# A change to a kernel

A Trainium2 kernel in raw Bass. Each change is traced through the code before it is run; then its result is given, and at the end why.

## The inputs

From the reference program:

~~~python
kernel_name = 'mk_gnn_preln_d4_gnn_r16_d17e28'
~~~

The reference program's inputs, by name, type and shape:

~~~text
x: float32 [6250, 128]
src: int32 [200000]
dst: int32 [200000]
edge_type_8: int32 [200000]
node_type_4: int32 [6250]
L0_gnn_W_k: float32 [4, 128, 128]
L0_gnn_W_q: float32 [4, 128, 128]
L0_gnn_W_v: float32 [4, 128, 128]
L0_gnn_W_pre: float32 [4, 128, 128]
L0_gnn_W_a: float32 [4, 128, 128]
L0_gnn_rel_att: float32 [4, 8, 32, 32]
L0_gnn_rel_msg: float32 [4, 8, 32, 32]
L0_gnn_rel_pri: float32 [4, 8]
L0_gnn_skip: float32 [4]
L1_gnn_ln1_g: float32 [128]
L1_gnn_ln1_b: float32 [128]
L1_gnn_W: float32 [128, 128]
L1_gnn_att_src: float32 [4, 32]
L1_gnn_att_dst: float32 [4, 32]
L1_gnn_gat_b: float32 [128]
L1_gnn_ln2_g: float32 [128]
L1_gnn_ln2_b: float32 [128]
L1_gnn_w1: float32 [128, 256]
L1_gnn_b1: float32 [256]
L1_gnn_w2: float32 [256, 128]
L1_gnn_b2: float32 [128]
L2_gnn_weight: float32 [128, 128]
L2_gnn_bias: float32 [128]
L3_gnn_Wq: float32 [128, 128]
L3_gnn_Wk: float32 [128, 128]
L3_gnn_Wv: float32 [128, 128]
L3_gnn_Wo: float32 [128, 128]
L3_gnn_bo: float32 [128]
L3_gnn_W1: float32 [256, 128]
L3_gnn_b1: float32 [256]
L3_gnn_W2: float32 [128, 256]
L3_gnn_b2: float32 [128]
L3_gnn_bn1_w: float32 [128]
L3_gnn_bn1_b: float32 [128]
L3_gnn_bn2_w: float32 [128]
L3_gnn_bn2_b: float32 [128]
~~~

## The kernel

This version passes the check below. Parts that the changes do not touch are left out, as marked.

~~~python
from contextlib import ExitStack, contextmanager
import numpy as np
import concourse.bass as bass
from concourse import mybir
ALU = mybir.AluOpType
ACT = mybir.ActivationFunctionType
AX = mybir.AxisListType
F32 = mybir.dt.float32
BF16 = mybir.dt.bfloat16
I32 = mybir.dt.int32
U16 = mybir.dt.uint16
P = 128
N = 6250
NT = -(-N // P)
NP = NT * P
TAIL = N - (NT - 1) * P
# ... lines 17 to 25 left out
D = 128
# ... lines 27 to 29 left out
LN_EPS = 1e-5
LAM = 0.3
SLOPE = 0.2
def bcast(ap, shape):
    return ap.unsqueeze(len(ap.shape)).broadcast_to(shape)
class Phase:
    def __init__(self, nc, name, ctx):
        self.nc, self.name, self.ctx, self.sems = nc, name, ctx, []
    def sb(self, name, shape, dt=F32):
        return self.ctx.enter_context(self.nc.sbuf_tensor(f"{self.name}_{name}", shape, dt))
    def ps(self, name, shape, dt=F32):
        return self.ctx.enter_context(self.nc.psum_tensor(f"{self.name}_{name}", shape, dt))
    def sem(self, name):
        self.sems.append(self.nc.alloc_semaphore(f"{self.name}_{name}"))
        return self.sems[-1]
@contextmanager
def phase(nc, name):
    with ExitStack() as ctx:
        p = Phase(nc, name, ctx)
        yield p
    nc.clear_and_free_semaphores(p.sems)
    nc.all_engine_barrier()
class Chain:
    def __init__(self, eng, sem):
        self.eng, self.sem, self.n = eng, sem, 0
# ... lines 55 to 65 left out
def known(t, least):
    return not isinstance(t, int) or t >= least
# ... lines 68 to 77 left out
class LayerNorm:
    def __init__(self, p, x, out, square, relu, gamma=None, beta=None):
        self.x, self.out, self.square, self.relu, self.gamma, self.beta = x, out, square, relu, gamma, beta
        self.mean, self.var, self.rstd = (p.sb(n, [P, NT]) for n in ("mean", "var", "rstd"))
        self.centred, self.squared, self.var_ready, self.std_ready, self.steps, self.done = (
            p.sem(n) for n in ("ln_centred", "ln_squared", "ln_var", "ln_std", "ln_steps", "ln_done"))
    def vector(self, nc, dve):
        link = Chain(dve, self.steps)
# ... lines 86 to 97 left out
        if self.gamma is not None:
# ... lines 99 to 101 left out
            last = nc.vector.tensor_tensor(self.out, self.out, self.beta.unsqueeze(1).broadcast_to(rows), ALU.add)
# ... lines 103 to 114 left out
        vis, tv, bv, shift = (p.sb(n, [VP, VC]) for n in ("vis", "tv", "bv", "shift"))
        tvi, bvi, turn, slot, due = (p.sb(n, [VP, VC], I32) for n in ("tvi", "bvi", "turn", "slot", "due"))
# ... lines 117 to 131 left out
        loaded, edges_in, rows_ready, spread, steps, plan_ready, idx_made, idx_turned, idx_taken, lines_out, lines_in = (
            p.sem(n) for n in ("loaded", "edges_in", "rows_ready", "spread", "steps", "plan_ready", "idx_made", "idx_turned", "idx_taken", "lines_out",
                              "lines_in"))
        gathered = [p.sem(f"gathered{k}") for k in range(VC)]
        made, stored, turned, taken = (p.sem(n) for n in ("made", "stored", "turned", "taken"))
# ... lines 137 to 164 left out
            def _(pool):
                pool.wait_ge(plan_ready, 1)
                for k in range(VC):
                    pool.indirect_dma_start(dst_g[:, k, :], None, edge["dst"],
                                            bass.IndirectOffsetOnAxis(ap=tvi[:, k:k + 1], axis=0)).then_inc(gathered[k], 16)
# ... lines 170 to 180 left out
                            mm = nc.tensor.transpose(ps[:, g, :], rows[:, k, g * P:(g + 1) * P], c["ident"][0:GP, 0:GP])
# ... lines 182 to 188 left out
                            mm = nc.tensor.transpose(ps[:, g, :], rows[:, k % 2, g * P:(g + 1) * P], c["ident"][0:VP, 0:VP])
# ... lines 190 to 308 left out
    return eng.bass.s_assert_within(value, 0, most, skip_runtime_bounds_check_because="plan_visits writes slots and blocks in their range")
# ... lines 310 to 366 left out
def softmax_pass(nc, name, c, dram, res, table, idx, width, dot, acc, q, hist=None, spare=None):
# ... lines 368 to 370 left out
        rows = p.sb("rows", [P, SLOTS, G * width])
# ... lines 372 to 416 left out
            def _(sp):
                if hist is not None:
                    sp.dma_start(source[:], idx.rearrange("p g t -> p (g t)")).then_inc(source_in, 16)
                supply(sp, idx, idx_r, idx_in, rows_ready)
            @block.gpsimd
            def _(pool):
                fetch(nc, pool, res, rows, table, width, idx_r, idx_in, rows_in, rows_ready, wv_done, slot_free)
# ... lines 424 to 434 left out
                    nc.tensor.transpose(ps_turn[:, 0:P], logit[:, r, :], c["ident"]).then_inc(turn_done, 1)
                def turn_back(w, r):
                    pe.wait_ge(run_done, w + 1)
                    nc.tensor.transpose(ps_turn[:, P:2 * P], run[:], c["ident"]).then_inc(back_done, 1)
# ... lines 439 to 780 left out
        rows = p.sb("rows", [P, SLOTS, G * aw])
# ... lines 782 to 797 left out
            def _(sp):
                sp.dma_start(local[:], dram["local"]).then_inc(local_in, 16)
                supply(sp, idx, idx_r, idx_in, rows_ready)
            @block.gpsimd
            def _(pool):
                fetch(nc, pool, res, rows, table, aw, idx_r, idx_in, rows_in, rows_ready, sum_done, slot_free)
# ... lines 804 to 843 left out
    width = 2 * D
    with phase(nc, name) as p:
        rows = p.sb("rows", [P, SLOTS, G * width])
# ... lines 847 to 866 left out
            def _(sp):
                supply(sp, idx, idx_r, idx_in, rows_ready)
            @block.gpsimd
            def _(pool):
                fetch(nc, pool, res, rows, table, width, idx_r, idx_in, rows_in, rows_ready, wv_done, slot_free)
# ... lines 872 to 992 left out
    def __init__(self, p, nc, c, x, typed=None, tag=""):
# ... lines 994 to 996 left out
        self.rows = p.sb(tag + "turned_rows", [P, 2, self.n, P])
        self.ps = [p.ps(f"{tag}ps_turned{k}", [P, T, P]) for k in range(2)]
        self.staged, self.turned, self.copied, self.made = (
            p.sem(tag + n) for n in ("staged", "turned", "copied", "made"))
# ... lines 1001 to 1016 left out
    def turn(self, pe, t, s):
        self.ahead(self.turn_tile, pe, t, s)
    def copy(self, act, t, s):
        self.ahead(self.copy_tile, act, t, s)
# ... lines 1021 to 1025 left out
            mm = self.nc.tensor.transpose(self.ps[s][:, y, :], self.staged_rows[:, s, y, :], self.c["ident"])
# ... lines 1027 to 1037 left out
            def _(dve):
                ln.vector(nc, dve)
            @block.scalar
            def _(act):
                ln.scalar(nc, act)
def tile(x, t):
    return x[:, bass.ds(t, 1), :].rearrange("p t d -> p (t d)")
def row_of(ap):
    return ap.rearrange("(o d) -> o d", o=1).broadcast_to([P, ap.shape[0]])
# ... lines 1047 to 1054 left out
        tr = TurnedRows(p, nc, c, h, typed)
        ps_kv, ps_qp = p.ps("ps_kv", [P, 2, 256]), p.ps("ps_qp", [P, 2, 256])
        ps_rel = [p.ps(f"ps_rel{j}", [P, 4, D]) for j in range(4)]
        loaded, zeroed, scaled, rel_in, steps, kv_made, kv_copied, rel_made, rel_k, rel_v, q_taken, pre_taken = (
            p.sem(n) for n in ("loaded", "zeroed", "scaled", "rel_in", "steps", "kv_made", "kv_copied", "rel_made",
                               "rel_k", "rel_v", "q_taken", "pre_taken"))
        stored = [p.sem("stored0"), p.sem("stored1")]
# ... lines 1062 to 1085 left out
            def _(pool):
                node_tiles(pool, lambda t, s, turn: tr.stage(pool, t, s))
# ... lines 1088 to 1152 left out
def typed_output(nc, c, w, x, h, typed, acc, mix, dram):
    with phase(nc, "l0post") as p:
# ... lines 1155 to 1158 left out
        tr = TurnedRows(p, nc, c, mix, typed)
        ps_out = p.ps("ps_out", [P, 2, 512])
        loaded, x_back, steps, negated, gated, mixed, done = (
            p.sem(n) for n in ("loaded", "x_back", "steps", "negated", "gated", "mixed", "done"))
        acc4 = acc.rearrange("p (t h w) -> p t h w", h=4, w=33)
        with nc.Block() as block:
            @block.sync
            def _(sp):
                sp.dma_start(wa[:], w["L0_gnn_W_a"].rearrange("t i o -> i t o")).then_inc(loaded, 16)
                sp.dma_start(skip[:], row_of(w["L0_gnn_skip"])).then_inc(loaded, 16)
                sp.dma_start(mix, dram["pre"]).then_inc(loaded, 16)
                sp.dma_start(x, w["x"]).then_inc(x_back, 16)
            @block.scalar
            def _(act):
                act.wait_ge(negated, 1)
                nc.scalar.activation(skip[:], skip[:], ACT.Exp, scale=-1.0).then_inc(gated, 1)
                node_tiles(act, lambda t, s, turn: tr.copy(act, t, s))
            @block.gpsimd
            def _(pool):
                pool.wait_ge(mixed, 1)
                node_tiles(pool, lambda t, s, turn: tr.stage(pool, t, s))
            @block.tensor
            def _(pe):
                def body(t, s, turn):
# ... lines 1183 to 1186 left out
                    for y in range(T):
                        mm = nc.tensor.matmul(ps_out[:, s, 0:D], tr.rows[:, s, y, :], wa[:, y, :], start=y == 0, stop=y == T - 1)
# ... lines 1189 to 1212 left out
                def body(t, s, turn):
                    dve.wait_ge(tr.made, t + 1)
                    nc.vector.scalar_tensor_tensor(tile(x, t), ps_out[:, s, 0:D], alpha[:, bass.ds(t, 1)], tile(x, t),
                                                   ALU.mult, ALU.add).then_inc(done, 1)
                node_tiles(dve, body)
def gat_tables(nc, c, w, g, acc, own, ad, dram):
    with phase(nc, "l1pre") as p:
        wt = p.sb("wt", [P, D])
        att = p.sb("att", [P, 2, D])
        part = p.sb("part", [P, NT, D])
        a_sum = p.sb("a_sum", [P, NT, 4])
        tr = TurnedRows(p, nc, c, g)
        ps_out = p.ps("ps_out", [P, 2, 512])
        loaded, steps, done, table_ready, table_out = (p.sem(n) for n in ("loaded", "steps", "done", "table_ready", "table_out"))
        acc4 = acc.rearrange("p (t h w) -> p t h w", h=4, w=33)
        with nc.Block() as block:
# ... lines 1229 to 1237 left out
            def _(act):
                node_tiles(act, lambda t, s, turn: tr.copy(act, t, s))
            @block.gpsimd
            def _(pool):
                node_tiles(pool, lambda t, s, turn: tr.stage(pool, t, s))
# ... lines 1243 to 1253 left out
            def _(dve):
                link = Chain(dve, steps)
                def body(t, s, turn):
                    dve.wait_ge(tr.made, t + 1)
                    nc.vector.tensor_scalar(acc[:, bass.ds(t * 132, 132)].rearrange("p (h w) -> p h w", w=33)[:, :, 0:32],
                                            ps_out[:, s, 0:D].rearrange("p (h f) -> p h f", f=32), 1.0, None, ALU.mult).then_inc(done, 1)
# ... lines 1260 to 1263 left out
                for i, out in ((0, acc4[:, :, :, 32]), (1, a_sum[:])):
                    for hh in range(4):
                        ins = nc.vector.tensor_tensor(rows4[:, :, hh, :], acc4[:, :, hh, 0:32],
# ... lines 1267 to 1279 left out
def gat_output(nc, c, w, h, acc, g, top, own, dram):
    with phase(nc, "l1post") as p:
        bias = p.sb("bias", [P, D])
        selves = p.sb("selves", [P, NT, 132])
        both, shares = p.sb("both", [P, NT, 4]), p.sb("shares", [P, 2, NT, 4])
        loaded, steps, selves_in, gaps_done, shares_done = (p.sem(n) for n in ("loaded", "steps", "selves_in", "gaps_done", "shares_done"))
        acc4, selves4 = acc.rearrange("p (t h w) -> p t h w", h=4, w=33), selves[:].rearrange("p t (h w) -> p t h w", w=33)
# ... lines 1287 to 1289 left out
            def _(sp):
                sp.dma_start(selves[:], dram["gat"].rearrange("(t p) f -> p t f", p=P)).then_inc(selves_in, 16)
                sp.dma_start(bias[:], row_of(w["L1_gnn_gat_b"])).then_inc(loaded, 16)
            @block.scalar
            def _(act):
                act.wait_ge(gaps_done, 2)
                nc.scalar.activation(shares[:], shares[:], ACT.Exp).then_inc(shares_done, 1)
# ... lines 1297 to 1314 left out
def feed_forward(nc, name, c, w1, b1, w2, b2, func, x, into):
    with phase(nc, name) as p:
        w1s, w2s = p.sb("w1s", [P, 2 * D]), p.sb("w2s", [P, 2, D])
        b1s, b2s = p.sb("b1s", [P, 2]), p.sb("b2s", [P, D])
        hidden = p.sb("hidden", [P, 2, 2, P])
        tr = TurnedRows(p, nc, c, x)
        ps_hid, ps_out = p.ps("ps_hid", [P, 2, 2, 256]), p.ps("ps_out", [P, 2, 512])
        loaded, hid_done, out_made, done, biased = (p.sem(n) for n in ("loaded", "hid_done", "out_made", "done", "biased"))
        with nc.Block() as block:
            @block.sync
            def _(sp):
                sp.dma_start(w1s[:], w1).then_inc(loaded, 16)
                sp.dma_start(w2s[:], w2.rearrange("(c k) o -> k c o", c=2)).then_inc(loaded, 16)
                sp.dma_start(b1s[:], b1).then_inc(loaded, 16)
                sp.dma_start(b2s[:], row_of(b2)).then_inc(loaded, 16)
            @block.gpsimd
            def _(pool):
                node_tiles(pool, lambda t, s, turn: tr.stage(pool, t, s))
            @block.tensor
            def _(pe):
                pe.wait_ge(loaded, 64)
                def body(t, s, turn):
                    tr.turn(pe, t, s)
                    pe.wait_ge(tr.copied, t + 1)
                    if known(t, 2):
                        pe.wait_ge(hid_done, t - 1)
                    for j in range(2):
                        mm = nc.tensor.matmul(ps_hid[:, s, j, 0:P], w1s[:, j * D:(j + 1) * D], tr.rows[:, s, 0, :], start=True, stop=True)
                    mm.then_inc(tr.made, 1)
                    if known(t, 1):
                        second(t - 1, 1 - s)
                def second(t, s):
                    pe.wait_ge(hid_done, t + 1)
                    if not isinstance(t, int) or t >= 1:
                        pe.wait_ge(done, t)
                    for j in range(2):
                        mm = nc.tensor.matmul(ps_out[:, s, 0:D], hidden[:, s, j, :], w2s[:, j, :], start=j == 0, stop=j == 1)
                    mm.then_inc(out_made, 1)
# ... lines 1353 to 1355 left out
            def _(act):
                act.wait_ge(loaded, 64)
                def body(t, s, turn):
                    tr.copy(act, t, s)
                    act.wait_ge(tr.made, t + 1)
                    if known(t, 2):
                        act.wait_ge(out_made, t - 1)
                    for j in range(2):
                        ins = nc.scalar.activation(hidden[:, s, j, :], ps_hid[:, s, j, 0:P], func, bias=b1s[:, j:j + 1])
                    ins.then_inc(hid_done, 1)
                node_tiles(act, body)
            @block.vector
            def _(dve):
                dve.wait_ge(loaded, 64)
                nc.vector.tensor_tensor(into, into, b2s[:].unsqueeze(1).broadcast_to([P, NT, D]), ALU.add).then_inc(biased, 1)
                dve.wait_ge(biased, 1)
                def body(t, s, turn):
                    dve.wait_ge(out_made, t + 1)
                    nc.vector.tensor_tensor(tile(into, t), tile(into, t), ps_out[:, s, 0:D], ALU.add).then_inc(done, 1)
                node_tiles(dve, body)
def conv_table(nc, h, out_deg, part, dram):
    with phase(nc, "l2pre") as p:
        steps, clipped, rooted, ready, stored = (p.sem(n) for n in ("steps", "clipped", "rooted", "ready", "stored"))
        with nc.Block() as block:
            @block.scalar
            def _(act):
                act.wait_ge(clipped, 1)
                nc.scalar.activation(out_deg, out_deg, ACT.Sqrt).then_inc(rooted, 1)
            @block.vector
            def _(dve):
                link = Chain(dve, steps)
                nc.vector.tensor_scalar(out_deg, out_deg, 1.0, None, ALU.max).then_inc(clipped, 1)
                dve.wait_ge(rooted, 1)
                link(nc.vector.reciprocal(out_deg, out_deg))
                nc.vector.memset(part[:, :, D:D + 1], 1.0)
                nc.vector.tensor_tensor(part[:, :, 0:D], h, bcast(out_deg, [P, NT, D]), ALU.mult).then_inc(ready, 1)
            @block.sync
            def _(sp):
# ... lines 1394 to 1580 stand in the diff
        "feat": nc.dram_tensor("visit_features", (NV, 5, GE), BF16).ap(),
        "idx_typed": nc.dram_tensor("typed_sources", (P, NGP, G), I32).ap(),
        "local": nc.dram_tensor("visit_locals", (P, NV * G), BF16).ap(),
        "idx_src": nc.dram_tensor("sources", (P, NGP, G), I32).ap(),
        "flag": nc.dram_tensor("visit_flags", (NV, G * 4, P), BF16).ap(),
        "kv_typed": nc.dram_tensor("kv_typed", (NT, P, R * 2 * D), F32).ap(),
        "pre": nc.dram_tensor("pre_rows", (P, NT, D), F32).ap(),
        "gat": nc.dram_tensor("gat_rows", (NP, 132), F32).ap(),
        "conv": nc.dram_tensor("conv_rows", (NP, D + 1), F32).ap(),
        "kv": nc.dram_tensor("kv_rows", (NT, P, 2 * D), F32).ap(),
    }
    with ExitStack() as ctx:
        def sb(name, shape, dt=F32):
            return ctx.enter_context(nc.sbuf_tensor(name, shape, dt))
        x = sb("x", [P, NT, D])
        top, own, out_deg = sb("top", [P, NT * 4]), sb("own", [P, NT * 4]), sb("out_deg", [P, NT])
        a_dst = sb("a_dst", [P, NT * 12], BF16)
        typed, kinds = sb("typed", [P, NT, T]), sb("kinds", [P, NT], I32)
        ident, ones, ones_last = sb("ident", [P, P]), sb("ones", [P, P]), sb("ones_last", [P, P])
        col_f, col_feat = sb("col_f", [5, P]), sb("col_feat", [5, P], BF16)
        iota_f, iota_bf = sb("iota_f", [P, P]), sb("iota_bf", [P, P], BF16)
        res = {
            "seat": sb("seat_rows", [P, (NV + AHEAD) * 4], U16), "top": top,
# ... lines 1604 to 1607 left out
        with phase(nc, "load") as p:
            loaded, steps = p.sem("loaded"), p.sem("steps")
            with nc.Block() as block:
                @block.sync
                def _(sp):
                    sp.dma_start(x[:], w["x"]).then_inc(loaded, 16)
                    sp.dma_start(kinds[:], w["node_type_4"]).then_inc(loaded, 16)
                    sp.dma_start(ident[:], consts["ident"]).then_inc(loaded, 16)
                    sp.dma_start(col_f[:], consts["col_feat"]).then_inc(loaded, 16)
                    sp.dma_start(iota_f[:], consts["iota"].broadcast_to([P, P])).then_inc(loaded, 16)
                    sp.dma_start(ones_last[:], consts["ones_last"]).then_inc(loaded, 16)
# ... lines 1619 to 1632 left out
        sums = sb("sums", [P, NT * 136])
        square = sums[:, 0:NT * D].rearrange("p (t d) -> p t d", d=D)
        def clear_sums():
            with phase(nc, "clear%d" % len(cleared)) as p:
                cleared.append(1)
                with nc.Block() as block:
                    @block.vector
                    def _(dve):
                        nc.vector.memset(sums[:], 0.0).then_inc(p.sem("zeroed"), 1)
        cleared = []
        norm_phase(nc, "ln0", x[:], h[:], square, relu=True)
        typed_tables(nc, c, w, h[:], typed[:], q[:], dram)
        clear_sums()
        q2 = q[:].rearrange("p t d -> p (t d)")
        softmax_pass(nc, "edges0", c, dram, res, dram["kv_typed"].rearrange("t p (r f) -> (t p r) f", r=R), dram["idx_typed"],
                     2 * D, True, sums[:, 0:NT * 132], q2, spare=x[:].rearrange("p t d -> p (t d)")[:, 0:WIDE * GE].bitcast(BF16))
        typed_output(nc, c, w, x[:], h[:], typed[:], sums[:, 0:NT * 132], q[:], dram)
        norm_phase(nc, "ln1", x[:], h[:], square, relu=True)
        for_rows(nc, "ln1g", w["L1_gnn_ln1_g"], w["L1_gnn_ln1_b"], h[:], q[:], square)
        gat_tables(nc, c, w, q[:], sums[:, 0:NT * 132], own[:], a_dst[:], dram)
        softmax_pass(nc, "edges1", c, dram, res, dram["gat"], dram["idx_src"], 132, False, sums[:, 0:NT * 132],
                     a_dst[:], hist=out_deg[:], spare=q2[:, 0:WIDE * GE].bitcast(BF16))
        gat_output(nc, c, w, h[:], sums[:, 0:NT * 132], q[:], top[:], own[:], dram)
        for_rows(nc, "ln2g", w["L1_gnn_ln2_g"], w["L1_gnn_ln2_b"], q[:], h[:], square, add=x[:])
        feed_forward(nc, "ffn1", c, w["L1_gnn_w1"], w["L1_gnn_b1"], w["L1_gnn_w2"], w["L1_gnn_b2"], ACT.Gelu, h[:], x[:])
        norm_phase(nc, "ln2", x[:], h[:], square, relu=True)
        conv = sums[:, 0:NT * (D + 1)]
        conv3 = conv.rearrange("p (t f) -> p t f", t=NT)
# ... lines 1661 to 1689 stand in the diff
        ln = LayerNorm(p, x, out, square, False, g[:], b[:])
        loaded = p.sem("loaded")
        with nc.Block() as block:
            @block.sync
            def _(sp):
                sp.dma_start(g[:], row_of(gamma)).then_inc(loaded, 16)
                sp.dma_start(b[:], row_of(beta)).then_inc(loaded, 16)
            @block.vector
            def _(dve):
                dve.wait_ge(loaded, 32)
                ln.vector(nc, dve)
                if add is not None:
                    nc.vector.tensor_tensor(add, add, x, ALU.add).then_inc(p.sem("added"), 1)
            @block.scalar
            def _(act):
                ln.scalar(nc, act)
def kernel(**inputs):
    import concourse.bacc as _bacc
    from concourse.bass_utils import run_bass_kernel_spmd as _run
    arrays = {k: np.ascontiguousarray(v) for k, v in inputs.items()}
    def nodes(a, fill=0):
        pad = np.full((NP - N,) + a.shape[1:], fill, a.dtype)
        return np.ascontiguousarray(np.concatenate([a, pad]).reshape((NT, P) + a.shape[1:]).swapaxes(0, 1))
# ... lines 1713 to 1743 left out
~~~

## The check

Each version is built for the chip and then run in the instruction-level simulator with its race detector on. The run must end, and the outputs must be finite and agree with the reference within bounds. A version can fail by a data race, a semaphore race, a deadlock, NaN or inf, wrong values, a read of memory that it has not written, or a refusal by the build. The simulator fills memory that was never written with NaN and refuses most reads of bytes that still belong to an earlier tile.

## Change 1, to the kernel above

~~~diff
--- before.py
+++ after.py
@@ -1394,187 +1394,301 @@
                 sp.wait_ge(ready, 1)
                 sp.dma_start(dram["conv"].rearrange("(t p) f -> p t f", p=P), part).then_inc(stored, 16)
                 sp.wait_ge(stored, 16)
-def conv_output(nc, c, w, x, acc, g):
-    with phase(nc, "l2post") as p:
-        wt, bias, deg = p.sb("wt", [P, D]), p.sb("bias", [P, D]), p.sb("deg", [P, NT])
-        tr = TurnedRows(p, nc, c, acc[:, :, 0:D])
-        ps_out = p.ps("ps_out", [P, 2, 512])
-        loaded, steps, clipped, rooted, done = (p.sem(n) for n in ("loaded", "steps", "clipped", "rooted", "done"))
+CH = 7
+SETS = NT // CH
+COLS = 4 * P
+LOTS = -(-NP // COLS)
+def column_of(ap):
+    return ap.rearrange("(d o) -> d o", o=1)
+class TileNorm:
+    def __init__(self, p, tag):
+        self.stats, self.mv = p.sb(tag + "stats", [P, NT, 6]), p.sb(tag + "mv", [P, NT, 2])
+        self.rstd, self.shift = p.sb(tag + "rstd", [P, NT]), p.sb(tag + "shift", [P, NT])
+        self.counted, self.joined, self.raised, self.rooted, self.turned_over, self.ready = (
+            p.sem(tag + n) for n in ("counted", "joined", "raised", "rooted", "turned_over", "ready"))
+    def count(self, nc, rows, t):
+        nc.vector.bn_stats(self.stats[:, t, :], rows).then_inc(self.counted, 1)
+    def close(self, nc, dve, t):
+        if t % CH < CH - 1:
+            return
+        k, few = t // CH, slice(t + 1 - CH, t + 1)
+        dve.wait_ge(self.counted, t + 1)
+        for u in range(t + 1 - CH, t + 1):
+            ins = nc.vector.bn_aggr(self.mv[:, u, :], self.stats[:, u, :])
+        ins.then_inc(self.joined, 1)
+        dve.wait_ge(self.joined, k + 1)
+        nc.vector.tensor_scalar(self.rstd[:, few], self.mv[:, few, 1], LN_EPS, None, ALU.add).then_inc(self.raised, 1)
+    def root(self, nc, act, t):
+        if t % CH < CH - 1:
+            return
+        k, few = t // CH, slice(t + 1 - CH, t + 1)
+        act.wait_ge(self.raised, k + 1)
+        nc.scalar.activation(self.rstd[:, few], self.rstd[:, few], ACT.Sqrt).then_inc(self.rooted, 1)
+    def settle(self, nc, dve, t):
+        if t % CH < CH - 1:
+            return
+        k, few = t // CH, slice(t + 1 - CH, t + 1)
+        dve.wait_ge(self.rooted, k + 1)
+        nc.vector.reciprocal(self.rstd[:, few], self.rstd[:, few]).then_inc(self.turned_over, 1)
+        dve.wait_ge(self.turned_over, k + 1)
+        nc.vector.scalar_tensor_tensor(self.shift[:, few], self.mv[:, few, 0], -1.0, self.rstd[:, few],
+                                       ALU.mult, ALU.mult).then_inc(self.ready, 1)
+def in_turn(count, *works):
+    for i in range(count + max(late for late, _ in works)):
+        for late, work in works:
+            if 0 <= i - late < count:
+                work(i - late)
+def attention_inputs(nc, c, w, x, sums, h, q, dram):
+    with phase(nc, "l3pre") as p:
+        wt, bias, wqkv = p.sb("wt", [P, D]), p.sb("bias", [P, D]), p.sb("wqkv", [P, 3, D])
+        deg = p.sb("deg", [P, NT])
+        turned, out, normed = p.sb("turned", [P, 2, D]), p.sb("out", [P, 2, D]), p.sb("normed", [P, 2, D])
+        kv = p.sb("kv", [P, 2, CH, 2 * D])
+        norm = TileNorm(p, "ln3_")
+        ps_turned, ps_out, ps_flat, ps_qkv = ([p.ps(f"{n}{j}", [P, 512]) for j in range(2)] for n in ("ps_turned", "ps_out", "ps_flat", "ps_qkv"))
+        acc = sums[:, 0:NT * (D + 1)].rearrange("p (t f) -> p t f", t=NT)
+        piece = NT * 136 // SETS
+        (loaded, clipped, rooted, scaled, turn_done, turn_copied, out_made, out_taken, x_done, norm_done, flat_done, flat_copied,
+         qkv_made, q_taken, kv_taken, stored, cleared) = (p.sem(n) for n in (
+             "loaded", "clipped", "rooted", "scaled", "turn_done", "turn_copied", "out_made", "out_taken", "x_done", "norm_done",
+             "flat_done", "flat_copied", "qkv_made", "q_taken", "kv_taken", "stored", "cleared"))
+        lag = 12
         with nc.Block() as block:
             @block.sync
             def _(sp):
                 sp.dma_start(wt[:], w["L2_gnn_weight"]).then_inc(loaded, 16)
                 sp.dma_start(bias[:], row_of(w["L2_gnn_bias"])).then_inc(loaded, 16)
+                for i, name in enumerate(("L3_gnn_Wq", "L3_gnn_Wk", "L3_gnn_Wv")):
+                    sp.dma_start(wqkv[:, i, :], w[name]).then_inc(loaded, 16)
+                for k in range(SETS):
+                    sp.wait_ge(kv_taken, (k + 1) * CH)
+                    sp.dma_start(dram["kv"][k * CH:(k + 1) * CH].rearrange("t p f -> p t f"), kv[:, k % 2]).then_inc(stored, 16)
+                sp.wait_ge(stored, 16 * SETS)
+            @block.gpsimd
+            def _(pool):
+                pool.wait_ge(clipped, 1)
+                for k in range(SETS):
+                    pool.wait_ge(turn_done, min(NT, -(-piece * (k + 1) // (D + 1))))
+                    nc.gpsimd.memset(sums[:, piece * k:piece * (k + 1)], 0.0).then_inc(cleared, 1)
+            @block.tensor
+            def _(pe):
+                pe.wait_ge(loaded, 80)
+                def turn_sums(t):
+                    if t >= 2:
+                        pe.wait_ge(turn_copied, t - 1)
+                    nc.tensor.transpose(ps_turned[t % 2][:, 0:P], acc[:, t, 0:D], c["ident"]).then_inc(turn_done, 1)
+                def convolve(t):
+                    pe.wait_ge(turn_copied, t + 1)
+                    if t >= 2:
+                        pe.wait_ge(out_taken, t - 1)
+                    nc.tensor.matmul(ps_out[t % 2][:, 0:D], turned[:, t % 2], wt[:], start=True, stop=True).then_inc(out_made, 1)
+                def turn_rows(t):
+                    pe.wait_ge(norm_done, t + 1)
+                    if t >= 2:
+                        pe.wait_ge(flat_copied, t - 1)
+                    nc.tensor.transpose(ps_flat[t % 2][:, 0:P], normed[:, t % 2], c["ident"]).then_inc(flat_done, 1)
+                def project(t):
+                    pe.wait_ge(flat_copied, t + 1)
+                    if t >= 2:
+                        pe.wait_ge(q_taken, t - 1)
+                    nc.tensor.matmul(ps_qkv[t % 2][:, 0:3 * D], h[:, t, :], wqkv[:], start=True, stop=True).then_inc(qkv_made, 1)
+                in_turn(NT, (0, turn_sums), (1, convolve), (lag, turn_rows), (lag + 2, project))
             @block.scalar
             def _(act):
                 act.wait_ge(clipped, 1)
                 nc.scalar.activation(deg[:], deg[:], ACT.Sqrt).then_inc(rooted, 1)
-                node_tiles(act, lambda t, s, turn: tr.copy(act, t, s))
-            @block.gpsimd
-            def _(pool):
-                node_tiles(pool, lambda t, s, turn: tr.stage(pool, t, s))
-            @block.tensor
-            def _(pe):
-                pe.wait_ge(loaded, 32)
-                def body(t, s, turn):
-                    tr.turn(pe, t, s)
-                    pe.wait_ge(tr.copied, t + 1)
-                    if known(t, 2):
-                        pe.wait_ge(done, t - 1)
-                    nc.tensor.matmul(ps_out[:, s, 0:D], tr.rows[:, s, 0, :], wt[:], start=True, stop=True).then_inc(tr.made, 1)
-                node_tiles(pe, body)
+                def copy_turned(t):
+                    act.wait_ge(turn_done, t + 1)
+                    if t >= 2:
+                        act.wait_ge(out_made, t - 1)
+                    nc.scalar.activation(turned[:, t % 2], ps_turned[t % 2][:, 0:P], ACT.Copy).then_inc(turn_copied, 1)
+                def normalise(t):
+                    act.wait_ge(norm.ready, t // CH + 1)
+                    if t >= 2:
+                        act.wait_ge(flat_done, t - 1)
+                    nc.scalar.activation(normed[:, t % 2], x[:, t, :], ACT.Relu, bias=norm.shift[:, t:t + 1],
+                                         scale=norm.rstd[:, t:t + 1]).then_inc(norm_done, 1)
+                def copy_flat(t):
+                    act.wait_ge(flat_done, t + 1)
+                    nc.scalar.activation(h[:, t, :], ps_flat[t % 2][:, 0:P], ACT.Copy).then_inc(flat_copied, 1)
+                def take_q(t):
+                    act.wait_ge(kv_taken, t + 1)
+                    nc.scalar.activation(q[:, t, :], ps_qkv[t % 2][:, 0:D], ACT.Copy, scale=0.25).then_inc(q_taken, 1)
+                in_turn(NT, (0, copy_turned), (4, lambda t: norm.root(nc, act, t)), (lag, normalise), (lag + 1, copy_flat), (lag + 4, take_q))
             @block.vector
             def _(dve):
-                link = Chain(dve, steps)
                 nc.vector.tensor_scalar(deg[:], acc[:, :, D], 1.0, None, ALU.max).then_inc(clipped, 1)
                 dve.wait_ge(rooted, 1)
-                link(nc.vector.reciprocal(deg[:], deg[:]))
-                dve.wait_ge(loaded, 32)
-                def body(t, s, turn):
-                    dve.wait_ge(tr.made, t + 1)
-                    nc.vector.scalar_tensor_tensor(tile(g, t), ps_out[:, s, 0:D], deg[:, bass.ds(t, 1)], bias[:],
-                                                   ALU.mult, ALU.add).then_inc(done, 1)
-                node_tiles(dve, body)
-                dve.wait_ge(done, NT)
-                link(nc.vector.tensor_scalar(g, g, 0.0, None, ALU.max))
-                link(nc.vector.tensor_tensor(x, x, g, ALU.add))
-def attention_tables(nc, c, w, h, q, dram):
-    with phase(nc, "l3pre") as p:
-        wt = p.sb("wt", [P, 3, D])
-        kv = p.sb("kv", [P, 2, 2 * D])
-        tr = TurnedRows(p, nc, c, h)
-        ps_out = [p.ps("ps_out0", [P, 512]), p.ps("ps_out1", [P, 512])]
-        loaded, q_taken, kv_taken = (p.sem(n) for n in ("loaded", "q_taken", "kv_taken"))
-        stored = [p.sem("stored0"), p.sem("stored1")]
+                nc.vector.reciprocal(deg[:], deg[:]).then_inc(scaled, 1)
+                dve.wait_ge(scaled, 1)
+                dve.wait_ge(loaded, 80)
+                def scale_out(t):
+                    dve.wait_ge(out_made, t + 1)
+                    if t >= 2:
+                        dve.wait_ge(x_done, t - 1)
+                    nc.vector.scalar_tensor_tensor(out[:, t % 2], ps_out[t % 2][:, 0:D], deg[:, t:t + 1], bias[:],
+                                                   ALU.mult, ALU.add).then_inc(out_taken, 1)
+                def add_out(t):
+                    dve.wait_ge(out_taken, t + 1)
+                    nc.vector.scalar_tensor_tensor(x[:, t, :], out[:, t % 2], 0.0, x[:, t, :], ALU.max, ALU.add).then_inc(x_done, 1)
+                def count(t):
+                    dve.wait_ge(x_done, t + 1)
+                    norm.count(nc, x[:, t, :], t)
+                def take_kv(t):
+                    dve.wait_ge(qkv_made, t + 1)
+                    if t % CH == 0 and t >= 2 * CH:
+                        dve.wait_ge(stored, 16 * (t // CH - 1))
+                    nc.vector.tensor_copy(kv[:, t // CH % 2, t % CH, :], ps_qkv[t % 2][:, D:3 * D]).then_inc(kv_taken, 1)
+                in_turn(NT, (2, scale_out), (3, count), (5, lambda t: norm.settle(nc, dve, t)), (lag + 3, take_kv), (2, add_out),
+                        (4, lambda t: norm.close(nc, dve, t)))
+def finish_layers(nc, c, w, h, sums, y, x, out):
+    with phase(nc, "l3post") as p:
+        wo, w1, w2 = p.sb("wo", [P, D]), p.sb("w1", [P, 2 * D]), p.sb("w2", [P, 2, D])
+        b1, cols = p.sb("b1", [P, 2]), p.sb("cols", [P, 6])
+        mix, turned = p.sb("mix", [P, 2, 4, D]), p.sb("turned", [P, 2, COLS])
+        hidden = p.sb("hidden", [P, 2, 2, COLS])
+        stats, mv = p.sb("stats", [P, 2, LOTS, 6]), p.sb("mv", [P, 2, 2])
+        std, scale, shift = p.sb("std", [P, 2]), p.sb("scale", [P, 2]), p.sb("shift", [P, 2])
+        ps_turned, ps_out = [p.ps(f"ps_turned{j}", [P, COLS]) for j in range(2)], [p.ps(f"ps_out{j}", [P, COLS]) for j in range(2)]
+        ps_hid = [[p.ps(f"ps_hid{j}{i}", [P, COLS]) for i in range(2)] for j in range(2)]
+        bo, b2, bn_w, bn_b = cols[:, 0:1], cols[:, 1:2], cols[:, 2:4], cols[:, 4:6]
+        (loaded, steps, mixed, turn_done, copied, out_made, y_done, counted, applied, hid_made, hid_done, ffn_made, ffn_done, recounted,
+         finished, back_done, added, stored, raised, rooted) = (p.sem(n) for n in (
+             "loaded", "steps", "mixed", "turn_done", "copied", "out_made", "y_done", "counted", "applied", "hid_made", "hid_done",
+             "ffn_made", "ffn_done", "recounted", "finished", "back_done", "added", "stored", "raised", "rooted"))
+        acc4 = sums.rearrange("p (t h w) -> p t h w", h=8, w=17)
+        def lot(k):
+            return slice(4 * k, min(4 * k + 4, NT))
+        def width(k):
+            return min(COLS, NP - k * COLS)
+        def real(k):
+            return min(COLS, N - k * COLS)
+        def part(ap, k):
+            return ap[:, k * COLS:k * COLS + width(k)]
         with nc.Block() as block:
             @block.sync
             def _(sp):
-                for i, name in enumerate(("L3_gnn_Wq", "L3_gnn_Wk", "L3_gnn_Wv")):
-                    sp.dma_start(wt[:, i, :], w[name]).then_inc(loaded, 16)
-                def store(t, s, turn):
-                    sp.wait_ge(kv_taken, t + 1)
-                    sp.dma_start(dram["kv"][bass.ds(t, 1)].rearrange("t p f -> (t p) f"), kv[:, s]).then_inc(stored[s], 16)
-                node_tiles(sp, store)
-                sp.wait_ge(stored[0], 16 * (NT // 2 + 1))
-                sp.wait_ge(stored[1], 16 * (NT // 2))
+                sp.dma_start(wo[:], w["L3_gnn_Wo"]).then_inc(loaded, 16)
+                sp.dma_start(w1[:], w["L3_gnn_W1"]).then_inc(loaded, 16)
+                sp.dma_start(w2[:], w["L3_gnn_W2"].rearrange("(c k) o -> k c o", c=2)).then_inc(loaded, 16)
+                sp.dma_start(b1[:], w["L3_gnn_b1"]).then_inc(loaded, 16)
+                with nc.allow_non_contiguous_dma(reason="six vectors of 128 numbers, one number a partition"):
+                    for i, name in enumerate(("L3_gnn_bo", "L3_gnn_b2", "L3_gnn_bn1_w", "L3_gnn_bn2_w", "L3_gnn_bn1_b", "L3_gnn_bn2_b")):
+                        sp.dma_start(cols[:, i:i + 1], column_of(w[name])).then_inc(loaded, 16)
+                for k in range(LOTS):
+                    sp.wait_ge(added, k + 1)
+                    if k < LOTS - 1:
+                        sp.dma_start(out[k * COLS:(k + 1) * COLS].rearrange("(t p) d -> p t d", p=P), x[:, lot(k), :]).then_inc(stored, 16)
+                    else:
+                        sp.dma_start(out[k * COLS:N], x[0:TAIL, NT - 1, :]).then_inc(stored, 16)
+                sp.wait_ge(stored, 16 * LOTS)
+            @block.tensor
+            def _(pe):
+                pe.wait_ge(loaded, 160)
+                def turn_mix(k):
+                    pe.wait_ge(mixed, k + 1)
+                    if k >= 2:
+                        pe.wait_ge(copied, k - 1)
+                    for j in range(width(k) // P):
+                        mm = nc.tensor.transpose(ps_turned[k % 2][:, j * P:(j + 1) * P], mix[:, k % 2, j, :], c["ident"])
+                    mm.then_inc(turn_done, 1)
+                def project(k):
+                    pe.wait_ge(copied, k + 1)
+                    if k >= 2:
+                        pe.wait_ge(y_done, k - 1)
+                    nc.tensor.matmul(ps_out[k % 2][:, 0:width(k)], wo[:], turned[:, k % 2, 0:width(k)], start=True, stop=True).then_inc(out_made, 1)
+                def hide(k):
+                    pe.wait_ge(applied, k + 1)
+                    if k >= 2:
+                        pe.wait_ge(hid_done, k - 1)
+                    for i in range(2):
+                        mm = nc.tensor.matmul(ps_hid[k % 2][i][:, 0:width(k)], w1[:, i * D:(i + 1) * D], part(y, k), start=True, stop=True)
+                    mm.then_inc(hid_made, 1)
+                def show(k):
+                    pe.wait_ge(hid_done, k + 1)
+                    if k >= 2:
+                        pe.wait_ge(ffn_done, k - 1)
+                    for i in range(2):
+                        mm = nc.tensor.matmul(ps_turned[k % 2][:, 0:width(k)], w2[:, i, :], hidden[:, k % 2, i, 0:width(k)],
+                                              start=i == 0, stop=i == 1)
+                    mm.then_inc(ffn_made, 1)
+                def turn_back(k):
+                    pe.wait_ge(finished, k + 1)
+                    if k >= 2:
+                        pe.wait_ge(added, k - 1)
+                    for j in range(width(k) // P):
+                        mm = nc.tensor.transpose(ps_out[k % 2][:, j * P:(j + 1) * P], y[:, k * COLS + j * P:k * COLS + (j + 1) * P], c["ident"])
+                    mm.then_inc(back_done, 1)
+                in_turn(LOTS, (0, turn_mix), (1, project))
+                in_turn(LOTS, (0, hide), (1, show))
+                in_turn(LOTS, (0, turn_back))
             @block.scalar
             def _(act):
-                def body(t, s, turn):
-                    tr.copy(act, t, s)
-                    act.wait_ge(kv_taken, t + 1)
-                    nc.scalar.activation(tile(q, t), ps_out[s][:, 0:D], ACT.Copy, scale=0.25).then_inc(q_taken, 1)
-                node_tiles(act, body)
-            @block.gpsimd
-            def _(pool):
-                node_tiles(pool, lambda t, s, turn: tr.stage(pool, t, s))
-            @block.tensor
-            def _(pe):
-                pe.wait_ge(loaded, 48)
-                def body(t, s, turn):
-                    tr.turn(pe, t, s)
-                    pe.wait_ge(tr.copied, t + 1)
-                    if known(t, 2):
-                        pe.wait_ge(q_taken, t - 1)
-                        pe.wait_ge(kv_taken, t - 1)
-                    nc.tensor.matmul(ps_out[s][:, 0:3 * D], tr.rows[:, s, 0, :], wt[:], start=True, stop=True).then_inc(tr.made, 1)
-                node_tiles(pe, body)
-            @block.vector
-            def _(dve):
-                def body(t, s, turn):
-                    dve.wait_ge(tr.made, t + 1)
-                    if known(t, 2):
-                        dve.wait_ge(stored[s], turn * 16)
-                    nc.vector.tensor_copy(kv[:, s], ps_out[s][:, D:3 * D]).then_inc(kv_taken, 1)
-                node_tiles(dve, body)
-def attention_output(nc, c, w, h, acc, g, out):
-    with phase(nc, "l3post") as p:
-        wt, bias = p.sb("wt", [P, D]), p.sb("bias", [P, D])
-        tr = TurnedRows(p, nc, c, g)
-        ps_out = p.ps("ps_out", [P, 2, 512])
-        loaded, steps, mixed, done = (p.sem(n) for n in ("loaded", "steps", "mixed", "done"))
-        acc4 = acc.rearrange("p (t h w) -> p t h w", h=8, w=17)
-        with nc.Block() as block:
-            @block.sync
-            def _(sp):
-                sp.dma_start(wt[:], w["L3_gnn_Wo"]).then_inc(loaded, 16)
-                sp.dma_start(bias[:], row_of(w["L3_gnn_bo"])).then_inc(loaded, 16)
-            @block.scalar
-            def _(act):
-                node_tiles(act, lambda t, s, turn: tr.copy(act, t, s))
-            @block.gpsimd
-            def _(pool):
-                pool.wait_ge(mixed, 1)
-                node_tiles(pool, lambda t, s, turn: tr.stage(pool, t, s))
-            @block.tensor
-            def _(pe):
-                pe.wait_ge(loaded, 32)
-                def body(t, s, turn):
-                    tr.turn(pe, t, s)
-                    pe.wait_ge(tr.copied, t + 1)
-                    if known(t, 2):
-                        pe.wait_ge(done, t - 1)
-                    nc.tensor.matmul(ps_out[:, s, 0:D], tr.rows[:, s, 0, :], wt[:], start=True, stop=True).then_inc(tr.made, 1)
-                node_tiles(pe, body)
+                def root(i):
+                    act.wait_ge(raised, i + 1)
+                    nc.scalar.activation(std[:, i:i + 1], std[:, i:i + 1], ACT.Sqrt).then_inc(rooted, 1)
+                for k in range(LOTS):
+                    act.wait_ge(turn_done, k + 1)
+                    if k >= 2:
+                        act.wait_ge(out_made, k - 1)
+                    nc.scalar.activation(turned[:, k % 2, 0:width(k)], ps_turned[k % 2][:, 0:width(k)], ACT.Copy).then_inc(copied, 1)
+                root(0)
+                for k in range(LOTS):
+                    act.wait_ge(hid_made, k + 1)
+                    if k >= 2:
+                        act.wait_ge(ffn_made, k - 1)
+                    for i in range(2):
+                        ins = nc.scalar.activation(hidden[:, k % 2, i, 0:width(k)], ps_hid[k % 2][i][:, 0:width(k)], ACT.Relu, bias=b1[:, i:i + 1])
+                    ins.then_inc(hid_done, 1)
+                root(1)
             @block.vector
             def _(dve):
                 link = Chain(dve, steps)
                 z = acc4[:, :, :, 16]
                 link(nc.vector.tensor_scalar(z, z, 1e-6, None, ALU.add))
                 link(nc.vector.reciprocal(z, z))
-                nc.vector.tensor_tensor(g.rearrange("p t (h f) -> p t h f", f=16), acc4[:, :, :, 0:16],
-                                        bcast(z, [P, NT, 8, 16]), ALU.mult).then_inc(mixed, 1)
-                dve.wait_ge(loaded, 32)
-                link(nc.vector.tensor_tensor(out, h, bias[:].unsqueeze(1).broadcast_to([P, NT, D]), ALU.add))
-                def body(t, s, turn):
-                    dve.wait_ge(tr.made, t + 1)
-                    nc.vector.tensor_tensor(tile(out, t), tile(out, t), ps_out[:, s, 0:D], ALU.add).then_inc(done, 1)
-                node_tiles(dve, body)
-def batch_norm(nc, name, c, weight, bias, x, square, add_to=None):
-    with phase(nc, name) as p:
-        wr, br, mean, scale = (p.sb(n, [P, D]) for n in ("wr", "br", "mean", "scale"))
-        slab = p.sb("slab", [P, 2, D])
-        ps_mean, ps_var = p.ps("ps_mean", [P, 512]), p.ps("ps_var", [P, 512])
-        loaded, steps, mean_made, centred, squared, var_made, var_ready, rooted = (
-            p.sem(n) for n in ("loaded", "steps", "mean_made", "centred", "squared", "var_made", "var_ready", "rooted"))
-        def rows(ap):
-            return ap.unsqueeze(1).broadcast_to([P, NT, D])
-        with nc.Block() as block:
-            @block.sync
-            def _(sp):
-                sp.dma_start(wr[:], row_of(weight)).then_inc(loaded, 16)
-                sp.dma_start(br[:], row_of(bias)).then_inc(loaded, 16)
-            @block.tensor
-            def _(pe):
-                def column_sums(ps, v):
-                    nc.tensor.matmul(ps[:, 0:D], c["ones_last"], v[:, NT - 1, :], start=True, stop=False)
-                    with pe.Fori(0, NT - 2) as t:
-                        nc.tensor.matmul(ps[:, 0:D], c["ones"], tile(v, t), start=False, stop=False)
-                    return nc.tensor.matmul(ps[:, 0:D], c["ones"], v[:, NT - 2, :], start=False, stop=True)
-                column_sums(ps_mean, x).then_inc(mean_made, 1)
-                pe.wait_ge(squared, 1)
-                column_sums(ps_var, square).then_inc(var_made, 1)
-            @block.scalar
-            def _(act):
-                act.wait_ge(centred, 1)
-                nc.scalar.activation(square, x, ACT.Square).then_inc(squared, 1)
-                act.wait_ge(var_ready, 1)
-                nc.scalar.activation(scale[:], scale[:], ACT.Sqrt).then_inc(rooted, 1)
-            @block.vector
-            def _(dve):
-                link = Chain(dve, steps)
-                dve.wait_ge(mean_made, 1)
-                link(nc.vector.tensor_scalar(mean[:], ps_mean[:, 0:D], 1.0 / N, None, ALU.mult))
-                nc.vector.tensor_tensor(x, x, rows(mean[:]), ALU.subtract).then_inc(centred, 1)
-                dve.wait_ge(var_made, 1)
-                nc.vector.tensor_scalar(scale[:], ps_var[:, 0:D], 1.0 / N, LN_EPS, ALU.mult, ALU.add).then_inc(var_ready, 1)
-                dve.wait_ge(rooted, 1)
-                link(nc.vector.reciprocal(scale[:], scale[:]))
-                dve.wait_ge(loaded, 32)
-                link(nc.vector.tensor_tensor(scale[:], scale[:], wr[:], ALU.mult))
-                link(nc.vector.tensor_tensor(x, x, rows(scale[:]), ALU.mult))
-                link(nc.vector.tensor_tensor(x, x, rows(br[:]), ALU.add))
-                if add_to is not None:
-                    link(nc.vector.tensor_tensor(add_to, add_to, x, ALU.add))
+                dve.wait_ge(loaded, 160)
+                def mix_heads(k):
+                    if k >= 2:
+                        dve.wait_ge(turn_done, k - 1)
+                    tiles = width(k) // P
+                    nc.vector.tensor_tensor(mix[:, k % 2, 0:tiles].rearrange("p t (h f) -> p t h f", f=16), acc4[:, lot(k), :, 0:16],
+                                            bcast(acc4[:, lot(k), :, 16], [P, tiles, 8, 16]), ALU.mult).then_inc(mixed, 1)
+                def add_rows(k):
+                    dve.wait_ge(out_made, k + 1)
+                    nc.vector.scalar_tensor_tensor(part(y, k), ps_out[k % 2][:, 0:width(k)], bo, part(h, k), ALU.add, ALU.add).then_inc(y_done, 1)
+                def count(k):
+                    dve.wait_ge(y_done, k + 1)
+                    nc.vector.bn_stats(stats[:, 0, k, :], y[:, k * COLS:k * COLS + real(k)]).then_inc(counted, 1)
+                def fit(i, counts):
+                    dve.wait_ge(counts, LOTS)
+                    link(nc.vector.bn_aggr(mv[:, i, :], stats[:, i].rearrange("p k s -> p (k s)")))
+                    nc.vector.tensor_scalar(std[:, i:i + 1], mv[:, i, 1:2], LN_EPS, None, ALU.add).then_inc(raised, 1)
+                    dve.wait_ge(rooted, i + 1)
+                    link(nc.vector.reciprocal(std[:, i:i + 1], std[:, i:i + 1]))
+                    link(nc.vector.tensor_tensor(scale[:, i:i + 1], std[:, i:i + 1], bn_w[:, i:i + 1], ALU.mult))
+                    link(nc.vector.scalar_tensor_tensor(shift[:, i:i + 1], mv[:, i, 0:1], -1.0, scale[:, i:i + 1], ALU.mult, ALU.mult))
+                    link(nc.vector.tensor_tensor(shift[:, i:i + 1], shift[:, i:i + 1], bn_b[:, i:i + 1], ALU.add))
+                def apply(k):
+                    nc.vector.tensor_scalar(part(y, k), part(y, k), scale[:, 0:1], shift[:, 0:1], ALU.mult, ALU.add).then_inc(applied, 1)
+                def add_ffn(k):
+                    dve.wait_ge(ffn_made, k + 1)
+                    dve.wait_ge(applied, k + 1)
+                    nc.vector.scalar_tensor_tensor(part(y, k), ps_turned[k % 2][:, 0:width(k)], b2, part(y, k), ALU.add, ALU.add).then_inc(ffn_done, 1)
+                def recount(k):
+                    dve.wait_ge(ffn_done, k + 1)
+                    nc.vector.bn_stats(stats[:, 1, k, :], y[:, k * COLS:k * COLS + real(k)]).then_inc(recounted, 1)
+                def finish_lot(k):
+                    nc.vector.tensor_scalar(part(y, k), part(y, k), scale[:, 1:2], shift[:, 1:2], ALU.mult, ALU.add).then_inc(finished, 1)
+                def add_back(k):
+                    dve.wait_ge(back_done, k + 1)
+                    nc.vector.tensor_tensor(x[:, lot(k), :], x[:, lot(k), :], ps_out[k % 2][:, 0:width(k)].rearrange("p (t d) -> p t d", d=D),
+                                            ALU.add).then_inc(added, 1)
+                in_turn(LOTS, (0, mix_heads), (2, add_rows), (3, count))
+                fit(0, counted)
+                in_turn(LOTS, (0, apply), (3, add_ffn), (4, recount))
+                fit(1, recounted)
+                in_turn(LOTS, (0, finish_lot), (1, add_back))
 def graph_layers(nc, w, consts, out):
     dram = {
         "lines": nc.dram_tensor("visit_lines", (3, NV), I32).ap(),
@@ -1661,29 +1775,9 @@
         conv_table(nc, h[:], out_deg[:], conv3, dram)
         clear_sums()
         conv_pass(nc, "edges2", c, dram, res, dram["conv"], dram["idx_src"], conv)
-        conv_output(nc, c, w, x[:], conv3, q[:])
-        norm_phase(nc, "ln3", x[:], h[:], square, relu=True)
-        attention_tables(nc, c, w, h[:], q[:], dram)
-        clear_sums()
+        attention_inputs(nc, c, w, x[:], sums[:], h[:], q[:], dram)
         clipped_pass(nc, "edges3", c, dram, res, dram["kv"].rearrange("t p f -> (t p) f"), dram["idx_src"], sums[:], q2)
-        hn = square
-        attention_output(nc, c, w, h[:], sums[:], q[:], h[:])
-        batch_norm(nc, "bn1", c, w["L3_gnn_bn1_w"], w["L3_gnn_bn1_b"], h[:], square)
-        with phase(nc, "copy3") as p:
-            with nc.Block() as block:
-                @block.vector
-                def _(dve):
-                    nc.vector.tensor_copy(q[:], h[:]).then_inc(p.sem("copied"), 1)
-        feed_forward(nc, "ffn3", c, w["L3_gnn_W1"], w["L3_gnn_b1"], w["L3_gnn_W2"], w["L3_gnn_b2"], ACT.Relu, h[:], q[:])
-        batch_norm(nc, "bn2", c, w["L3_gnn_bn2_w"], w["L3_gnn_bn2_b"], q[:], square, add_to=x[:])
-        with phase(nc, "store") as p:
-            stored = p.sem("stored")
-            with nc.Block() as block:
-                @block.sync
-                def _(sp):
-                    sp.dma_start(out[0:(NT - 1) * P].rearrange("(t p) d -> p t d", p=P), x[:, 0:NT - 1, :]).then_inc(stored, 16)
-                    sp.dma_start(out[(NT - 1) * P:N], x[0:TAIL, NT - 1, :]).then_inc(stored, 16)
-                    sp.wait_ge(stored, 32)
+        finish_layers(nc, c, w, h[:].rearrange("p t d -> p (t d)"), sums[:], q2, x[:], out)
 def for_rows(nc, name, gamma, beta, x, out, square, add=None):
     with phase(nc, name) as p:
         g, b = p.sb("gamma", [P, D]), p.sb("beta", [P, D])
~~~

### Trace

1. Hunks in order.
- Hunk 1 removes `conv_output`, `attention_tables`, `attention_output`, `batch_norm`. It adds `TileNorm`, `in_turn`, `attention_inputs` (phase l3pre: four pairs of [P,512] PSUM tensors, `kv` of [P,2,7,256], one `stored` semaphore, the clearing of `sums`) and `finish_layers` (phase l3post: `ps_turned`, `ps_out`, `ps_hid`, feature-major `y`, two batch norms, the output stores).
- Hunk 2 replaces the calls: ln3, the clear, copy3, ffn3, bn1, bn2 and store go.

2. Constants: NT = 49, NP = 6272, TAIL = 106, SETS = 7, LOTS = 13, last lot 128 wide with 106 real columns. `piece` = 49·136/7 = 952, and 7·952 = 6664 covers all of `sums`. PSUM is 4·2 = 8 banks in l3pre and 2+2+4 = 8 in l3post, which fills PSUM exactly; each fp32 [P,512] is one bank. The removed phases used no semaphore outside themselves.

3. Does the Pool clear overtake readers? Piece 0 covers columns 0..951; tile 7 starts at 903, and `turn_done` >= ceil(952/129) = 8 covers it. Piece 6 needs min(49,52) = 49. The count column D is read earlier by DVE, and `pool.wait_ge(clipped, 1)` orders that. Closed.

4. Deadlock in l3pre? At trip i, PE does turn_sums(i), convolve(i-1), turn_rows(i-12), project(i-14). ACT does copy_turned(i), root(i-4), normalise(i-12), copy_flat(i-13), take_q(i-16). DVE does scale_out(i-2), count(i-3), settle(i-5), take_kv(i-15), add_out(i-2), close(i-4).
- First set: close(6) at DVE trip 10 needs out_made 9, from PE trip 9; root(6) sits at ACT trip 10, settle(6) at DVE trip 11, normalise(0) at ACT trip 12.
- PE trip 16: project(2) waits `q_taken` 1, which is take_q(0) at ACT trip 16; that waits take_kv(0) at DVE trip 15, which needs project(0) at PE trip 14. ACT trip 16 otherwise needs turn_sums(16), issued ahead of project(2) in the same PE trip.
- The offsets repeat to the last tile, so there is no cycle.

5. PSUM and double buffers in l3pre. `ps_qkv[t%2]` is read by DVE, then by ACT after `act.wait_ge(kv_taken, t + 1)`; project(t) waits `q_taken` t-1, thus both reads of t-2. `ps_flat` is held by `flat_copied`, `ps_turned` by `turn_copied`, `ps_out` by `out_taken`. `turned` is held by `out_made`, `normed` by `flat_done`, `out` by `x_done`. No bank is shared without order.

6. TileNorm: seven bn_aggr run, the last increments `joined`; `dve.wait_ge(self.joined, k + 1)` precedes the read of `mv`. The VectorE queue is strict FIFO by the Trainium skill's PSUM page, so the last completion covers the other six. `raised`, `rooted`, `turned_over`, `ready` then step by one per set. Relu(rstd·x − mean·rstd) matches the old norm. x is complete there, since count(t) waited `x_done` t+1.

7. The `kv` ring and its stores. SP runs `sp.wait_ge(kv_taken, (k + 1) * CH)` and then a DMA with `.then_inc(stored, 16)`, with no wait between two stores. DVE runs `if t % CH == 0 and t >= 2 * CH: dve.wait_ge(stored, 16 * (t // CH - 1))`.
- t = 0 and t = 7 write slots 0 and 1 with no wait; both are free.
- kv_taken = 7 lets SP issue store 0 (reads slot 0). kv_taken = 14 lets SP issue store 1 (reads slot 1).
- t = 14 writes slot 0 and waits `stored` >= 16. It is the very next take_kv after number 13, so store 1 may already be in flight.
Can store 1's increments meet this wait? Nothing makes SP hold store 1 until store 0 has completed, or until take_kv(14) has passed its wait. Up to 32 increments from two unordered DMAs aim at the same semaphore, and a threshold of 16 does not name which.

8. Does being on one SP queue settle it? The DMA page of the Trainium skill says completion is not FIFO per issuing engine, and that two DMAs in flight sharing one semaphore can pass an intermediate wait before the earlier one has landed; it asks for one semaphore per slot in flight. The seven tiles between issues give store 0 a head start, but that is time, not an order. The same appears at t = 21 (threshold 32 with store 2 possibly in flight), up to t = 42 (threshold 80, store 5). The removed code waited on `stored[s]` per slot; the new name tuple makes a single `stored`. The consequence would be an overwrite of slot 0 while store 0 reads it. This suspicion stays open as a fault.

9. Other multi-DMA waits: `loaded` >= 80 in l3pre is all five loads; `loaded` >= 160 in l3post is 4 + 6 = 10 loads; the final `stored` waits are 16·7 and 16·13, full totals. Each of those is met only when everything has landed.

10. finish_layers, first part. mix(k) waits `turn_done` k-1, turn_mix `copied` k-1, project `y_done` k-1, ACT `out_made` k-1. Lot 0, lot 6 and lot 12 (width 128, one tile, slice(48,49)) agree in shape. `h` holds the transposed rows from `copy_flat`, so adding `part(h, k)` to a feature-major product is consistent. bn_stats takes `real(k)`, 106 in lot 12, leaving pads out.

11. Second and third parts. show(k) overwrites `ps_turned` only after `hid_done` k+1, and ACT does those after all its copies. add_ffn writes y after `ffn_made`, hence after hide read it. turn_back reuses `ps_out` after `finished`, following all `y_done`; later trips wait `added` k-1. The x store waits `added` k+1. Each scalar_tensor_tensor has one PSUM tensor input, legal by the PSUM page. The residuals (y + ffn + b2, then x + y) match the old order.

12. Space: l3pre adds about 21 KiB, of which `kv` is 14336 bytes; l3post about 20 KiB. The edge phases' `rows` sizes rest on left-out constants, so no total is formed. Chain's body is also left out; its printed uses show it linking each instruction.

13. Weighing: all handshakes close except the wait on `stored`. It is first met at t = 14 of l3pre, before l3post begins. The expected report is a semaphore wait that either of two unordered DMAs can meet; the overwrite of `kv` would be its consequence. What remains for a pass is that the detector might treat the two SP stores as ordered. The forecast is a semaphore race.

Verdict before the run: it fails with a semaphore race (chance of passing: 17 in 100).

### Result

The version failed with a semaphore race.

~~~text
SemaphoreRace: DVE (I-23103) waits for semaphore $121 l3pre_stored >= 16, which can be met by SP (I-21765) (incremented it to 16) and also by SP (I-21767) (incremented it to 32): on hardware the wait may pass after either.
~~~

## Trying a fix

Steps 7 and 8 found this fault: I-21765 and I-21767 are stores 0 and 1, and the DVE wait is `stored` >= 16 at t = 14. Each later store must be ordered after its predecessor's completion; moving SP's final wait into the loop does that for every threshold.

~~~diff
--- before.py
+++ after.py
@@ -1464,5 +1464,5 @@
                     sp.wait_ge(kv_taken, (k + 1) * CH)
                     sp.dma_start(dram["kv"][k * CH:(k + 1) * CH].rearrange("t p f -> p t f"), kv[:, k % 2]).then_inc(stored, 16)
-                sp.wait_ge(stored, 16 * SETS)
+                    sp.wait_ge(stored, 16 * (k + 1))
             @block.gpsimd
             def _(pool):
~~~

Store k+1 is issued only after SP has seen 16·(k+1), so its increments come after all those that DVE's threshold counts. The last trip still waits for 112. No cycle arises: take_kv(14) needs store 0, which needs only the first seven tiles. No memory or semaphore is added. The risk left is a fault in later l3pre trips or in l3post, which the first report hid; the handshakes there recount cleanly. Chance of passing: 87 in 100.

The patched version passed the check.

The run confirms that ordering each store behind the completed one before it removes the report; the patched version was not run on a chip. It cures the fault but adds more order than needed, giving up the overlap of two stores in flight. "Each later store must be ordered after its predecessor's completion" is too strong: one semaphore per slot would also do. In l3post `stored` needs no mending, as its only wait is for the full total.

## Why change 1 failed

Among DMAs that share a semaphore, an increment that a wait does not count is safe only when ordered after the wait or after the increments that it counted. The DMA page of the Trainium skill asks for one semaphore per slot in flight. The removed `stored[s]` gave that.

On a chip the stored rows could be wrong: engines of both stores can fill the count while slot 0 is still being read, and `tensor_copy` then overwrites it. Not run.

The trace in hindsight. Steps 7 and 8 decided it. Recounting the thresholds (16 at t = 14, 32 at 21, 80 at 42), `loaded` at 80 and 160, the clear's 952 columns and the PSUM banks finds agreement. One sentence of step 11 is too wide: the `scalar_tensor_tensor` that makes `shift` in `fit` has no PSUM input at all, so the limit of one PSUM input still holds. The result settles the doubt in step 13 about whether the checker orders the two SP stores: it does not. The patched version changes only this handshake, so the other closures held in the simulator. Step 12 formed no space total because the `rows` constants are left out, and the build accepted the allocation.

To carry over. When several DMAs share one counter, as when it replaces the per-slot semaphores of a double buffer, check at each partial wait whether every DMA that the wait does not count is ordered after the wait or after the completion of the DMAs that it counts. If one is ordered after neither, the count does not say which slot is free.
